# A change to a kernel

A Trainium2 kernel in raw Bass. Each change is traced through the code before it is run; then its result is given, and at the end why.

## The inputs

The reference program's inputs, by name, type and shape:

~~~text
x: float32 [3327, 256]
adj: float32 [3327, 3327]
L0_gnn_W1: float32 [64, 256]
L0_gnn_W2: float32 [64, 64]
L0_gnn_W3: float32 [64, 256]
L0_gnn_U1: float32 [2, 256, 256]
L0_gnn_U2: float32 [2, 256, 256]
L0_gnn_ln_g: float32 [256]
L0_gnn_ln_b: float32 [256]
L0_ffn_gamma: float32 [256]
L0_ffn_beta: float32 [256]
L0_ffn_Wr: float32 [256, 8]
L0_ffn_br: float32 [8]
L0_ffn_W1: float32 [8, 256, 512]
L0_ffn_b1: float32 [8, 512]
L0_ffn_W2: float32 [8, 512, 256]
L0_ffn_b2: float32 [8, 256]
~~~

## The kernel

This version passes the check below. Parts that the changes do not touch are left out, as marked.

~~~python
import concourse.bass as bass
from concourse import mybir
from contextlib import ExitStack
F32 = mybir.dt.float32
I32 = mybir.dt.int32
ALU = mybir.AluOpType
AX = mybir.AxisListType
ACT = mybir.ActivationFunctionType
P = 128
N = 3327
T = -(-N // P)
NP = T * P
LAST = N - (T - 1) * P
D = 256
DK = D // P
DA = 64
TOP_P = 0.9
EPS = 1e-5
CH = 512
CHUNKS = [(c, min(CH, NP - c)) for c in range(0, NP, CH)]
G8 = 8
NC8 = T * G8
WIN0 = 32
WIN = 64
HALVINGS = 3
AIM = 0.3 * WIN
TOP = 16.5
LN16 = 2.772588722239781
MAGIC = 12582912.0
HALF = T // 2
GROUPS = [(g, min(4, T - g)) for g in range(0, T, 4)]
E8 = 8
HID = 512
HC = HID // P
def run_turns(eng, turn):
# ... lines 36 to 40 left out
    for k in range(T - 2, T + 2):
        turn(k, k % 2)
def there(i):
    return not isinstance(i, int) or 0 <= i < T
def reach(eng, semaphore, value):
    if not isinstance(value, int) or value > 0:
        eng.wait_ge(semaphore, value)
def build(nc, a, out):
    ctx = ExitStack()
    with ctx:
        gnn = ctx.enter_context(ExitStack())
        def sb(name, shape, dt=F32):
            return gnn.enter_context(nc.sbuf_tensor(name, shape, dt))
        def sb2(name, shape, dt=F32):
            return ctx.enter_context(nc.sbuf_tensor(name, shape, dt))
        def pb(name, cols=512):
            return ctx.enter_context(nc.psum_tensor(name, [P, cols], F32))
        def sem(name):
            return ctx.enter_context(nc.semaphore(name))
        h_dram = nc.dram_tensor("h_dram", (P, T, D), F32, kind="Internal").ap()
        X0 = sb("X0", [P, T, D + 1])
        Xf1 = sb("Xf1", [P, T, D + 1])
        Xa1 = sb("Xa1", [P, T, D])
        QK = sb("QK", [P, NP])
# ... lines 65 to 85 left out
        wq_ps, wq_ok, xn_ok, xt_ps, xt_ok, qk_ps, qk_ok, c1 = (sem(n) for n in (
            "wq_ps", "wq_ok", "xn_ok", "xt_ps", "xt_ok", "qk_ps", "qk_ok", "c1"))
        xall = Xf1[:, :, 0:D]
        with nc.Block() as block:
            @block.sync
            def _(sp):
                sp.dma_start(xall, a["x"].rearrange("(t p) d -> p t d", p=P)).then_inc(x_in, 16)
                sp.dma_start(W1[:, :], a["W1"]).then_inc(w_in, 16)
                sp.dma_start(W2T[:, :], a["W2T"]).then_inc(w_in, 16)
                sp.dma_start(WqkT[:, :, 0:DA], a["W3T"].rearrange("(k p) n -> p k n", p=P)).then_inc(w_in, 16)
                sp.dma_start(U1T[:, :, :, :], a["U1T"].rearrange("s (k p) n -> p s k n", p=P)).then_inc(w_in, 16)
                sp.dma_start(U2T[:, :, :, :], a["U2T"].rearrange("s (k p) n -> p s k n", p=P)).then_inc(w_in, 16)
                sp.wait_ge(w_in, 80)
            @block.gpsimd
            def _(pool):
                pool.memset(ident[:, :], 0.0).then_inc(id0, 1)
                pool.wait_ge(id0, 1)
                pool.affine_select(out=ident[:, :], in_=ident[:, :], compare_op=ALU.not_equal, fill=1.0,
                                   base=0, pattern=[[-1, P]], channel_multiplier=1).then_inc(id1, 1)
            @block.vector
            def _(dve):
                dve.memset(X0[:, :, D:D + 1], 1.0)
                dve.wait_ge(x_in, 16)
                for t in range(T):
                    last = dve.bn_stats(stat[:, t, :], xall[:, t, :])
                last.then_inc(c1, 1)
                dve.wait_ge(c1, 1)
                for t in range(T):
                    last = dve.bn_aggr(mv[:, t, :], stat[:, t, :])
                last.then_inc(c1, 1)
                dve.wait_ge(c1, 2)
                dve.tensor_scalar(rstd[:, :], mv[:, :, 1], EPS, None, ALU.add).then_inc(st_ok, 1)
                dve.wait_ge(sq_ok, 1)
                dve.reciprocal(rstd[:, :], rstd[:, :]).then_inc(c1, 1)
                dve.wait_ge(wq_ps, 1)
                dve.tensor_copy(WqkT[:, :, DA:P], psM[:, 0:P].rearrange("p (k n) -> p k n", k=DK)).then_inc(wq_ok, 1)
                dve.wait_ge(c1, 3)
                for t in range(T):
                    dve.tensor_scalar(X0[:, t, 0:D], xall[:, t, :], mv[:, t, 0:1], rstd[:, t:t + 1],
                                      ALU.subtract, ALU.mult).then_inc(xn_ok, 1)
                dve.wait_ge(xn_ok, T)
                dve.memset(Xf1[:, :, D:D + 1], 1.0)
            @block.scalar
            def _(act):
                act.wait_ge(st_ok, 1)
                act.activation(rstd[:, :], rstd[:, :], ACT.Sqrt).then_inc(sq_ok, 1)
                for t in range(T):
                    act.wait_ge(xt_ps, t + 1)
                    if t >= 1:
                        act.wait_ge(qk_ps, t)
                    act.copy(xT[:, 0:DK, :], psT[t % 2][:, 0:D].rearrange("p (k n) -> p k n", k=DK)).then_inc(xt_ok, 1)
                    act.wait_ge(qk_ps, t + 1)
                    act.copy(QK[:, t * P:(t + 1) * P], psL[t % 2][:, 0:P]).then_inc(qk_ok, 1)
            @block.tensor
            def _(pe):
                pe.wait_ge(w_in, 80)
                for k in range(DK):
                    last = pe.matmul(psM[:, k * DA:(k + 1) * DA], W1[:, k * P:(k + 1) * P], W2T[:, :],
                                     start=True, stop=True)
                last.then_inc(wq_ps, 1)
                pe.wait_ge(id1, 1)
                pe.wait_ge(wq_ok, 1)
                for t in range(T):
                    pe.wait_ge(xn_ok, t + 1)
                    if t >= 2:
                        pe.wait_ge(xt_ok, t - 1)
                    for k in range(DK):
                        last = pe.transpose(psT[t % 2][:, k * P:(k + 1) * P], X0[:, t, k * P:(k + 1) * P], ident[:, :])
                    last.then_inc(xt_ps, 1)
                    pe.wait_ge(xt_ok, t + 1)
                    if t >= 2:
                        pe.wait_ge(qk_ok, t - 1)
                    for k in range(DK):
                        last = pe.matmul(psL[t % 2][:, 0:P], WqkT[:, k, :], xT[:, k, :], start=(k == 0), stop=(k == DK - 1))
                    last.then_inc(qk_ps, 1)
        L = sb("L", [P, NP])
        E = sb("E", [P, 2, NP])
        M = sb("M", [P, NP])
        adj = sb("adj", [P, 2, HALF, P])
        AT = sb("AT", [P, 2, 4, P])
        CL = sb("CL", [P, 2, NC8])
        CE = sb("CE", [P, 2, NC8])
        U = sb("U", [P, WIN])
# ... lines 169 to 172 left out
        S = sb("S", [P, 2])
        st = sb("st", [P, 4])
        new = sb("new", [P, 4])
        und = sb("und", [P, 4], I32)
        hiF = sb("hiF", [P, 2])
        tF = sb("tF", [P, 2])
        loF = sb("loF", [P, 2])
        sm = sb("sm", [P, 16])
        gei = sb("gei", [P, 2], I32)
        fl = sb("fl", [P, 32])
        flT = sb("flT", [P, 32])
        fr = sb("fr", [P, 1])
        fg = sb("fg", [1, 4])
        open_i = sb("open_i", [1, 1], I32)
        sinv = sb("sinv", [P, 2])
        rinv = sb("rinv", [P, 1])
        hx = sb("hx", [P, 2, D])
        def step(s):
            Xf, Xa = (X0, X0) if s == 0 else (Xf1, Xa1)
            qk = QK if s == 0 else QKn
            adj_in = [sem(f"adj_in{h}_{s}") for h in range(2)]
            hx_in = [sem(f"hx_in{h}_{s}") for h in range(2)]
            (adj_used, qw_ok, lg_ps, lg_ev, cl_ok, e_ok, a_ok, t_ps,
             t_ev, at_used, xw_ok, xt_ps, xt_ok, z_ps, h_ok, h_out, ce_ok, ch, g_ok, pch, probe_ok, probed, probed0, s_ok) = (
                sem(f"{name}_{s}") for name in (
                    "adj_used", "qw_ok", "lg_ps", "lg_ev", "cl_ok", "e_ok", "a_ok", "t_ps",
                    "t_ev", "at_used", "xw_ok", "xt_ps", "xt_ok", "z_ps", "h_ok", "h_out", "ce_ok", "ch", "g_ok", "pch", "probe_ok", "probed", "probed0", "s_ok"))
            NCH = len(CHUNKS)
            NG = len(GROUPS)
            with nc.Block() as block:
                @block.sync
                def _(sp):
                    for h in range(2):
                        sp.dma_start(adj[:, h, :, :], a["adjT"][0, :, h * HALF:(h + 1) * HALF, :]).then_inc(adj_in[h], 16)
                    with sp.Fori(1, T) as i:
                        for h in range(2):
                            free = sp.snap(i * 2 - 1 + h)
                            src = a["adjT"][bass.ds(i, 1), :, h * HALF:(h + 1) * HALF, :]
                            sp.wait_ge(adj_used, free)
                            sp.dma_start(adj[:, h, :, :], src.rearrange("a p j n -> p (a j) n")).then_inc(adj_in[h], 16)
                @block.gpsimd
                def _(pool):
                    n = [0]
                    def link(ins):
                        n[0] += 1
                        ins.then_inc(pch, 1)
                        pool.wait_ge(pch, n[0])
                    q = lambda k: pm[:, k:k + 1]
                    def guess(i, p):
                        TG, LT, GE = q(0), q(1), q(2)
                        pool.sem_clear(pch)
                        n[0] = 0
                        pool.wait_ge(s_ok, 1)
                        pool.sem_clear(s_ok)
                        pool.tensor_scalar(TG, SG[:, 0:1], TOP_P, None, ALU.mult)
                        pool.tensor_scalar(loG[:, 1:2], SG[:, 0:1], 0.95, None, ALU.mult)
                        pool.memset(tb[:, 0:1], TOP)
                        pool.memset(hiG[:, 1:2], 0.0)
                        link(pool.tensor_scalar(q(3), SG[:, 0:1], (1 - TOP_P) * 0.9 / NP, None, ALU.mult))
                        pool.tensor_copy(hiG[:, 0:1], tb[:, 0:1].bitcast(I32))
                        link(pool.tensor_copy(loG[:, 0:1], q(3).bitcast(I32)))
                        for r in range(HALVINGS):
                            link(pool.tensor_tensor(q(3), hiG[:, 0:1], loG[:, 0:1], ALU.add))
                            pool.tensor_scalar(tG[:, 0:1], q(3), 0.5, None, ALU.mult)
                            link(pool.tensor_scalar(tb[:, 0:1].bitcast(I32), q(3), 0.5, None, ALU.mult))
                            pool.tensor_scalar(ntb[:, 0:1], tb[:, 0:1], -1.0, None, ALU.mult).then_inc(probe_ok, 1)
                            pool.wait_ge(probed0, 1)
                            pool.sem_clear(probed0)
                            pool.wait_ge(probed, 1)
                            pool.sem_clear(probed)
                            link(pool.tensor_scalar(q(4), pr[:, 1:2], float(N), 0.5, ALU.add, ALU.mult))
                            link(pool.tensor_tensor(q(4), q(4), tb[:, 0:1], ALU.mult))
                            link(pool.tensor_tensor(tG[:, 1:2], q(4), pr[:, 0:1], ALU.add))
                            pool.tensor_scalar(LT, tG[:, 1:2], TG, None, ALU.is_lt)
                            pool.tensor_scalar(GE, tG[:, 1:2], TG, None, ALU.is_ge)
                            pool.tensor_tensor(dG[:, 0:2], tG[:, :], loG[:, :], ALU.subtract)
                            link(pool.tensor_tensor(dG[:, 2:4], tG[:, :], hiG[:, :], ALU.subtract))
                            pool.tensor_scalar(dG[:, 0:2], dG[:, 0:2], GE, None, ALU.mult)
                            link(pool.tensor_scalar(dG[:, 2:4], dG[:, 2:4], LT, None, ALU.mult))
                            pool.tensor_tensor(loG[:, :], loG[:, :], dG[:, 0:2], ALU.add)
                            link(pool.tensor_tensor(hiG[:, :], hiG[:, :], dG[:, 2:4], ALU.add))
                        link(pool.tensor_copy(tb[:, 0:1].bitcast(I32), hiG[:, 0:1]))
                        pool.tensor_tensor(q(5), loG[:, 1:2], hiG[:, 1:2], ALU.subtract)
                        pool.tensor_tensor(q(6), loG[:, 0:1], hiG[:, 0:1], ALU.subtract)
                        pool.tensor_tensor(q(4), TG, hiG[:, 1:2], ALU.subtract)
                        link(pool.tensor_scalar(q(3), tb[:, 0:1], AIM, None, ALU.mult))
                        pool.memset(q(7), -1.0)
                        pool.tensor_scalar(q(5), q(5), 1e-9, None, ALU.max)
                        link(pool.tensor_tensor(q(4), q(4), q(3), ALU.subtract))
                        link(pool.tensor_tensor(q(5), q(5), q(7), ALU.pow))
                        link(pool.tensor_tensor(q(4), q(4), q(5), ALU.mult))
                        link(pool.tensor_scalar(q(4), q(4), 0.0, 0.98, ALU.max, ALU.min))
                        link(pool.tensor_tensor(q(4), q(4), q(6), ALU.mult))
                        link(pool.tensor_tensor(q(4), q(4), hiG[:, 0:1], ALU.add))
                        pool.tensor_copy(aimed[:, p:p + 1].bitcast(I32), q(4)).then_inc(g_ok, 1)
                    def put(i, p):
                        dst = h_dram[:, bass.ds(i, 1), :]
                        pool.wait_ge(h_ok, i + 1)
                        pool.dma_start(dst, hb[:, p:p + 1, :]).then_inc(h_out, 16)
                    if s == 0:
                        with pool.Fori(0, T // 2) as m:
                            put(m * 2, 0)
                            put(m * 2 + 1, 1)
                    else:
                        for p in range(2):
                            pool.dma_start(hx[:, p:p + 1, :], h_dram[:, p:p + 1, :]).then_inc(hx_in[p], 16)
                        guess(0, 0)
                        guess(1, 1)
                        guess(2, 0)
                        with pool.Fori(0, T // 2 - 2) as m:
                            for p in range(2):
                                put(m * 2 + p, p)
                                pool.dma_start(hx[:, p:p + 1, :], h_dram[:, bass.ds(m * 2 + 2 + p, 1), :]).then_inc(hx_in[p], 16)
                                guess(m * 2 + 3 + p, 1 - p)
                        put(T - 4, 0)
                        pool.dma_start(hx[:, 0:1, :], h_dram[:, T - 2:T - 1, :]).then_inc(hx_in[0], 16)
                        guess(T - 1, 1)
                        put(T - 3, 1)
                        pool.dma_start(hx[:, 1:2, :], h_dram[:, T - 1:T, :]).then_inc(hx_in[1], 16)
                        put(T - 2, 0)
                        put(T - 1, 1)
                    pool.wait_ge(h_out, 16 * T)
                @block.tensor
                def _(pe):
                    def turned(i, p, g):
                        g0, n = GROUPS[g]
                        reach(pe, t_ev, i * NG + g - 1)
                        for y in range(n):
                            last = pe.transpose(psT[(p * NG + g) % 2][:, y * P:(y + 1) * P],
                                                E[:, p, (g0 + y) * P:(g0 + y + 1) * P], ident[:, :])
                        last.then_inc(t_ps, 1)
                    def attend(i, p, between):
                        pe.wait_ge(a_ok, i + 1)
                        turned(i, p, 0)
                        for g, (g0, n) in enumerate(GROUPS):
                            if g + 1 < NG:
                                turned(i, p, g + 1)
                            if g == 1:
                                between()
                            pe.wait_ge(t_ev, i * NG + g + 1)
                            if g == 0:
                                reach(pe, xw_ok, i)
                            for y in range(n):
                                jt = g0 + y
                                last = pe.matmul(psA[:, 0:D], AT[:, (p * NG + g) % 2, y, :], Xa[:, jt, 0:D],
                                                 start=(jt == 0), stop=(jt == T - 1))
                            last.then_inc(at_used, 1)
                    def post_turn(i, p):
                        pe.wait_ge(xw_ok, i + 1)
                        reach(pe, h_ok, i)
                        for y in range(4):
                            last = pe.transpose(psM[:, y * P:(y + 1) * P], xw[:, p, y // 2, (y % 2) * P:(y % 2 + 1) * P],
                                                ident[:, :])
                        last.then_inc(xt_ps, 1)
                    def post_products(i):
                        pe.wait_ge(xt_ok, i + 1)
                        for y in range(4):
                            w = U1T if y < 2 else U2T
                            last = pe.matmul(psM[:, 0:D], xT[:, y, :], w[:, s, y % 2, :], start=(y == 0), stop=(y == 3))
                        if s == 0:
                            for k in range(DK):
                                last = pe.matmul(psM[:, D:D + P], WqkT[:, k, :], xT[:, 2 + k, :], start=(k == 0), stop=(k == 1))
                        last.then_inc(z_ps, 1)
                    def diffuse(i, p):
                        reach(pe, xw_ok, i - 1)
                        for h in range(2):
                            pe.wait_ge(adj_in[h], i * 16 + 16)
# ... lines 340 to 344 left out
                    def logits(i, p):
                        pe.wait_ge(qw_ok, i + 1)
                        for c, (c0, w) in enumerate(CHUNKS):
                            reach(pe, lg_ev, i * NCH + c - 1)
                            pe.matmul(psL[(p * NCH + c) % 2][:, 0:w], qw[:, p, :], qk[0:DA, c0:c0 + w],
                                      start=True, stop=True).then_inc(lg_ps, 1)
                    def turn(k, p):
                        if there(k - 2):
                            post_turn(k - 2, p)
                        if there(k - 1):
                            attend(k - 1, 1 - p, lambda: post_products(k - 2) if there(k - 2) else None)
                        elif there(k - 2):
                            post_products(k - 2)
                        if there(k):
                            diffuse(k, p)
                        if there(k + 2):
                            logits(k + 2, p)
                    run_turns(pe, turn)
                @block.scalar
                def _(act):
                    def candidates(i, p):
                        act.wait_ge(cl_ok, i + 1)
                        act.activation(CE[:, p, :], CL[:, p, :], ACT.Exp, bias=nm[:, p:p + 1]).then_inc(ce_ok, 1)
                    def exponentials(i, p):
                        act.wait_ge(cl_ok, i + 1)
                        reach(act, t_ps, (i - 1) * NG)
                        act.activation(E[:, p, 0:N], L[:, 0:N], ACT.Exp, bias=nm[:, p:p + 1],
                                       accum_out=S[:, p:p + 1]).then_inc(e_ok, 1)
                    def probe(i, p):
                        act.wait_ge(e_ok, i + 1)
                        act.copy(SG[:, 0:1], S[:, p:p + 1]).then_inc(s_ok, 1)
                        for r in range(HALVINGS):
                            act.wait_ge(probe_ok, i * HALVINGS + r + 1)
                            act.activation(QK[:, 0:N], E[:, p, 0:N], ACT.Relu, bias=ntb[:, 0:1],
                                           accum_out=pr[:, 0:1]).then_inc(probed0, 1)
                            act.activation(X0[:, :, :].rearrange("p t d -> p (t d)")[:, 0:N], E[:, p, 0:N], ACT.Sign, bias=ntb[:, 0:1],
                                           accum_out=pr[:, 1:2]).then_inc(probed, 1)
                    def take_logits(i, p):
                        act.copy(qw[:, p, :], qk[DA:P, bass.ds(i * P, P)]).then_inc(qw_ok, 1)
                        if there(i - 1):
                            act.wait_ge(e_ok, i)
                        for c, (c0, w) in enumerate(CHUNKS):
                            act.wait_ge(lg_ps, i * NCH + c + 1)
                            act.copy(L[:, c0:c0 + w], psL[(p * NCH + c) % 2][:, 0:w]).then_inc(lg_ev, 1)
                    def take_turned(i, p, g):
                        g0, n = GROUPS[g]
                        gb = (p * NG + g) % 2
                        act.wait_ge(t_ps, i * NG + g + 1)
                        reach(act, at_used, i * NG + g - 1)
                        act.copy(AT[:, gb, 0:n, :], psT[gb][:, 0:n * P].rearrange("p (y n) -> p y n", y=n)).then_inc(t_ev, 1)
                    def take_rows(i):
                        act.wait_ge(xt_ps, i + 1)
                        reach(act, z_ps, i)
                        act.copy(xT[:, :, :], psM[:, :].rearrange("p (y n) -> p y n", y=4)).then_inc(xt_ok, 1)
                    def turn(k, p):
                        if there(k - 2):
                            take_rows(k - 2)
                        if there(k - 1):
                            for g in range(NG):
                                take_turned(k - 1, 1 - p, g)
                        if there(k + 1):
                            if s == 0:
                                candidates(k + 1, 1 - p)
                            exponentials(k + 1, 1 - p)
                            if s == 1:
                                probe(k + 1, 1 - p)
                        if there(k + 2):
                            take_logits(k + 2, p)
                    run_turns(act, turn)
                @block.vector
                def _(dve):
                    n = [0]
                    def link(ins):
                        n[0] += 1
                        ins.then_inc(ch, 1)
                        dve.wait_ge(ch, n[0])
                    def fresh():
                        dve.sem_clear(ch)
                        n[0] = 0
                    c = lambda k: sm[:, k:k + 1]
                    def largest(i, p):
                        fresh()
                        dve.wait_ge(lg_ev, (i + 1) * NCH)
                        link(dve.memset(c(15), 0.0))
                        if s == 0:
                            for t in range(T):
                                w = P if t < T - 1 else LAST
                                last = dve.max(CL[:, p, t * G8:(t + 1) * G8], L[:, t * P:t * P + w])
                            link(last)
                            link(dve.tensor_reduce(c(15), CL[:, p, :], AX.X, ALU.max))
                        else:
                            link(dve.tensor_reduce(c(15), L[:, 0:N], AX.X, ALU.max))
                        dve.tensor_scalar(nm[:, p:p + 1], c(15), -1.0, LN16, ALU.mult, ALU.add).then_inc(cl_ok, 1)
                    def window(C, W, TT, Fh):
                        link(dve.tensor_reduce(c(1), C[:, G8 - 1:NC8:G8], AX.X, ALU.max))
                        for r in range(W // G8):
                            link(dve.max(U[:, r * G8:(r + 1) * G8], C))
                            if r < W // G8 - 1:
                                link(dve.match_replace(C, U[:, r * G8:(r + 1) * G8], C, 0.0))
                        link(dve.tensor_tensor_scan(cum[:, 0:W], ones[:, 0:W], U[:, 0:W], Fh, ALU.mult, ALU.add))
                        link(dve.scalar_tensor_tensor(wv[:, 0:W], cum[:, 0:W], TT, U[:, 0:W], ALU.is_ge, ALU.mult))
                        dve.tensor_reduce(c(2), wv[:, 0:W], AX.X, ALU.max)
                        link(dve.tensor_tensor(c(3), U[:, W - 1:W], c(1), ALU.max))
                        dve.tensor_tensor(new[:, 3:4], c(2), c(3), ALU.is_le)
                        link(dve.tensor_tensor(new[:, 0:1], c(2), c(3), ALU.max))
                        link(dve.scalar_tensor_tensor(wv[:, 0:W], U[:, 0:W], new[:, 0:1], U[:, 0:W], ALU.is_gt, ALU.mult,
                                                      accum_out=c(4)))
                        link(dve.scalar_tensor_tensor(wv[:, 0:W], U[:, 0:W], new[:, 0:1], U[:, 0:W], ALU.is_ge, ALU.mult,
                                                      accum_out=c(5)))
                        link(dve.tensor_scalar(new[:, 1:3], sm[:, 4:6], Fh, None, ALU.add))
# ... lines 455 to 462 left out
                    def still():
                        return dve.value_load(open_i[0:1, 0:1])
# ... lines 465 to 492 left out
                    def select(i, p):
                        TT = c(0)
# ... lines 495 to 504 left out
                        else:
                            dve.wait_ge(g_ok, i + 1)
                            dve.tensor_copy(tF[:, 0:1], aimed[:, p:p + 1])
                            dve.memset(hiF[:, 0:1], TOP)
# ... lines 509 to 514 left out
                        with dve.While(still):
                            fresh()
                            for _ in range(HALVINGS):
# ... lines 518 to 520 left out
                                link(dve.scalar_tensor_tensor(M[:, :], E[:, p, :], tF[:, 0:1], E[:, p, :],
                                                              ALU.is_ge, ALU.mult, accum_out=tF[:, 1:2]))
                                bracket(TT)
                            link(dve.scalar_tensor_tensor(c(6), hiF[:, 0:1], -AIM, TT, ALU.mult, ALU.add))
                            dve.tensor_tensor(c(7), loF[:, 1:2], hiF[:, 1:2], ALU.subtract)
                            link(dve.tensor_tensor(c(6), c(6), hiF[:, 1:2], ALU.subtract))
                            link(dve.tensor_scalar(c(7), c(7), 1e-9, None, ALU.max))
                            link(dve.reciprocal(c(7), c(7)))
                            link(dve.tensor_tensor(c(6), c(6), c(7), ALU.mult))
                            link(dve.tensor_scalar(c(6), c(6), 0.0, 0.98, ALU.max, ALU.min))
                            link(dve.tensor_copy(c(8), hiF[:, 0:1].bitcast(I32)))
                            link(dve.scalar_tensor_tensor(c(7), loF[:, 0:1].bitcast(I32), 1.0, c(8), ALU.mult, ALU.subtract))
                            dve.tensor_tensor(c(9), c(6), c(7), ALU.mult)
                            link(dve.tensor_scalar(c(7), c(7), -512.0, None, ALU.is_ge))
                            link(dve.scalar_tensor_tensor(geo[:, 0:1], c(6), 0.0, c(7), ALU.is_le, ALU.max))
                            link(dve.tensor_tensor(tF[:, 0:1].bitcast(I32), c(8), c(9), ALU.add))
                            link(dve.copy_predicated(tF[:, 0:1], geo[:, 0:1], hiF[:, 0:1]))
                            below(p, TT)
                            any_row(st[:, 3:4])
                        fresh()
                    def keep(i, p):
                        TT, v, Fg, Fe = c(0), st[:, 0:1], st[:, 1:2], st[:, 2:3]
                        dve.tensor_tensor(c(2), Fe, Fg, ALU.subtract)
                        dve.tensor_tensor(c(3), TT, Fg, ALU.subtract)
                        link(dve.reciprocal(c(1), v))
                        link(dve.tensor_scalar(sm[:, 2:4], sm[:, 2:4], c(1), None, ALU.mult))
                        dve.tensor_scalar(c(10), c(2), MAGIC, -MAGIC, ALU.add, ALU.add)
                        link(dve.tensor_scalar(c(4), c(3), MAGIC, -MAGIC, ALU.add, ALU.add))
                        dve.tensor_scalar(c(10), c(10), 1.0, None, ALU.max)
                        link(dve.tensor_tensor(c(5), c(3), c(4), ALU.is_gt))
                        link(dve.tensor_tensor(c(4), c(4), c(5), ALU.add))
                        link(dve.scalar_tensor_tensor(c(4), c(4), 1.0, c(10), ALU.max, ALU.min))
                        dve.tensor_tensor(c(5), c(10), c(4), ALU.subtract)
                        link(dve.scalar_tensor_tensor(c(8), c(4), v, Fg, ALU.mult, ALU.add))
                        link(dve.scalar_tensor_tensor(c(8), S[:, p:p + 1], 1e-12, c(8), ALU.mult, ALU.max))
                        link(dve.reciprocal(sinv[:, p:p + 1], c(8)))
                        any_row(c(5))
                        with dve.If(still()):
# ... lines 559 to 562 left out
                            link(dve.tensor_scalar(M[:, :], E[:, p, :], v, c(5), ALU.is_equal, ALU.mult))
                            link(dve.scalar_tensor_tensor(E[:, p, :], E[:, p, :], v, E[:, p, :], ALU.is_ge, ALU.mult))
                            dve.tensor_tensor(E[:, p, :], E[:, p, :], M[:, :], ALU.subtract).then_inc(a_ok, 1)
                        with dve.Else():
                            dve.scalar_tensor_tensor(E[:, p, :], E[:, p, :], v, E[:, p, :],
                                                     ALU.is_ge, ALU.mult).then_inc(a_ok, 1)
                        fresh()
                    def rows(i, p):
                        dve.wait_ge(adj_used, i * 2 + 2)
                        link(dve.tensor_scalar(rinv[:, :], psR[p][:, D:D + 1], 1.0, None, ALU.add))
                        link(dve.reciprocal(rinv[:, :], rinv[:, :]))
                        link(dve.tensor_tensor(xw[:, p, 0, :], psR[p][:, 0:D],
                                               Xf[:, bass.ds(i, 1), 0:D].rearrange("p a d -> p (a d)"), ALU.add))
                        link(dve.tensor_scalar(xw[:, p, 0, :], xw[:, p, 0, :], rinv[:, :], None, ALU.mult))
                        dve.wait_ge(at_used, i * NG + NG)
                        dve.tensor_scalar(xw[:, p, 1, :], psA[:, 0:D], sinv[:, p:p + 1], None, ALU.mult).then_inc(xw_ok, 1)
                        if s == 0:
                            dve.wait_ge(xw_ok, i + 1)
                            dve.tensor_copy(Xf1[:, bass.ds(i, 1), 0:D], xw[:, p, 0:1, :])
                            dve.tensor_copy(Xa1[:, bass.ds(i, 1), :], xw[:, p, 1:2, :])
                    def sums(i, p):
                        if s == 0:
                            prev = X0[:, bass.ds(i, 1), 0:D].rearrange("p a d -> p (a d)")
                        else:
                            dve.wait_ge(hx_in[p], (i - p) * 8 + 16)
                            prev = hx[:, p, :]
                        reach(dve, h_out, i * 16)
                        dve.wait_ge(z_ps, i + 1)
                        if s == 0:
                            dve.tensor_copy(QKn[:, bass.ds(i * P, P)], psM[:, D:D + P])
                        dve.tensor_tensor(hb[:, p, :], psM[:, 0:D], prev, ALU.add).then_inc(h_ok, 1)
                    def turn(k, p):
                        if there(k + 1):
                            largest(k + 1, 1 - p)
                        if there(k):
                            select(k, p)
                            keep(k, p)
                        if there(k - 1):
                            rows(k - 1, 1 - p)
                        if there(k - 2):
                            sums(k - 2, p)
                    dve.memset(zer[:, :], 0.0)
                    dve.memset(ones[:, :], 1.0)
                    dve.memset(fl[:, :], 0.0)
                    link(dve.memset(E[:, :, N:NP], 0.0))
                    run_turns(dve, turn)
        zer = sb("zer", [P, 1])
        geo = sb("geo", [P, 2], I32)
        tS = sb("tS", [P, 2])
        pm = sb("pm", [P, 8])
        tb = sb("tb", [P, 1])
        loG = sb("loG", [P, 2])
        hiG = sb("hiG", [P, 2])
        tG = sb("tG", [P, 2])
        dG = sb("dG", [P, 4])
        SG = sb("SG", [P, 1])
        ntb = sb("ntb", [P, 1])
        pr = sb("pr", [P, 2])
        aimed = sb("aimed", [P, 2])
        step(0)
        step(1)
        gnn.close()
        xr = sb2("xr", [P, T, D])
        xn = sb2("xn", [P, T, D])
        xnT = sb2("xnT", [P, DK, NP])
        W1e = sb2("W1e", [P, DK, E8, HID])
        W2e = sb2("W2e", [P, HC, E8, D])
        b1T = sb2("b1T", [P, E8, HC])
        b2s = sb2("b2s", [E8, D])
        vec = sb2("vec", [P, 4, D])
        wr = sb2("wr", [P, DK, E8])
        brs = sb2("brs", [P, E8])
        idn = sb2("idn", [P, P])
        stat2 = sb2("stat2", [P, T, 6])
        mv2 = sb2("mv2", [P, T, 2])
        r1 = sb2("r1", [P, T])
        r2 = sb2("r2", [P, T])
        rl = sb2("rl", [P, T, E8])
# ... lines 641 to 646 left out
        with nc.Block() as block:
            @block.sync
            def _(sp):
                sp.dma_start(xn[:, :, :], h_dram).then_inc(f_h, 16)
                sp.dma_start(xr[:, :, :], a["x"].rearrange("(t p) d -> p t d", p=P)).then_inc(f_x, 16)
                sp.dma_start(vec[:, :, :], a["vec"]).then_inc(f_v, 16)
                sp.dma_start(wr[:, :, :], a["Wr"].rearrange("(k p) e -> p k e", p=P)).then_inc(f_v, 16)
                sp.dma_start(brs[:, :], a["br"]).then_inc(f_v, 16)
                sp.dma_start(b2s[:, :], a["b2"]).then_inc(f_v, 16)
                sp.dma_start(b1T[:, :, :], a["b1T"]).then_inc(f_v, 16)
                sp.dma_start(W1e[:, :, :, :], a["W1e"]).then_inc(f_w, 16)
                sp.dma_start(W2e[:, :, :, :], a["W2e"]).then_inc(f_w, 16)
                sp.wait_ge(f_w, 32)
            @block.gpsimd
            def _(pool):
                pool.memset(idn[:, :], 0.0).then_inc(i0, 1)
                pool.wait_ge(i0, 1)
                pool.affine_select(out=idn[:, :], in_=idn[:, :], compare_op=ALU.not_equal, fill=1.0,
                                   base=0, pattern=[[-1, P]], channel_multiplier=1).then_inc(i1, 1)
            @block.vector
            def _(dve):
                n = [0]
                q = [0]
                def link(ins):
                    n[0] += 1
                    ins.then_inc(f_c, 1)
                    dve.wait_ge(f_c, n[0])
                def over_tiles(k):
                    return vec[:, k:k + 1, :].to_broadcast([P, T, D])
                def moments(src):
                    for t in range(T):
                        last = dve.bn_stats(stat2[:, t, :], src[:, t, :])
                    link(last)
                    for t in range(T):
                        last = dve.bn_aggr(mv2[:, t, :], stat2[:, t, :])
                    link(last)
                def rsqrt(r, var):
                    q[0] += 1
                    dve.tensor_scalar(r[:, :], var, EPS, None, ALU.add).then_inc(f_sq, 1)
                    dve.wait_ge(f_sqd, q[0])
                    link(dve.reciprocal(r[:, :], r[:, :]))
                def centre(dst, src, r):
                    for t in range(T):
                        last = dve.tensor_scalar(dst[:, t, :], src[:, t, :], mv2[:, t, 0:1], r[:, t:t + 1],
                                                 ALU.subtract, ALU.mult)
                    link(last)
                dve.wait_ge(f_h, 16)
# ... lines 694 to 708 left out
                link(dve.tensor_tensor(xn[:, :, :], xn[:, :, :], over_tiles(2), ALU.mult))
                dve.tensor_tensor(xn[:, :, :], xn[:, :, :], over_tiles(3), ALU.add).then_inc(f_xn, 1)
                dve.wait_ge(f_rp, 1)
                link(dve.tensor_tensor(rl[:, :, :], banks[4][:, 0:T * E8].rearrange("p (t e) -> p t e", e=E8),
# ... lines 713 to 716 left out
                link(dve.tensor_tensor(wf[:, :, :], rl[:, :, :], top[:, :, 0:1].to_broadcast([P, T, E8]), ALU.subtract))
                dve.tensor_tensor(rl[:, :, :], rl[:, :, :], top[:, :, 1:2].to_broadcast([P, T, E8]), ALU.is_ge).then_inc(f_rl, 1)
                dve.wait_ge(f_rl, 1)
                dve.wait_ge(f_ex, 1)
# ... lines 721 to 725 left out
                for t in range(T):
                    dve.wait_ge(f_bp, t + 1)
                    dve.tensor_tensor(xr[:, t, :], banks[6 + t % 2][:, 0:D], xr[:, t, :], ALU.add).then_inc(f_be, 1)
                dve.wait_ge(f_be, T)
            @block.scalar
            def _(act):
                for k, r in enumerate((r1, r1, r2)):
                    act.wait_ge(f_sq, k + 1)
                    act.activation(r[:, :], r[:, :], ACT.Sqrt).then_inc(f_sqd, 1)
                for g in range(T // 2):
                    act.wait_ge(f_tp, g + 1)
                    act.copy(xnT[:, :, g * 2 * P:(g + 1) * 2 * P],
                             banks[g % 4][:, :].rearrange("p (k n) -> p k n", k=DK)).then_inc(f_te, 1)
                act.wait_ge(f_rl, 1)
                act.activation(wf[:, :, :], wf[:, :, :], ACT.Exp).then_inc(f_ex, 1)
                for t in range(T):
                    act.wait_ge(f_wtp, t + 1)
                    act.copy(wT[:, t, :], banks[5][0:E8, (t % 4) * P:(t % 4 + 1) * P]).then_inc(f_wte, 1)
            @block.tensor
            def _(pe):
                pe.wait_ge(i1, 1)
                pe.wait_ge(f_xn, 1)
                for g in range(T // 2):
                    if g >= 4:
                        pe.wait_ge(f_te, g - 3)
                    for k in range(DK):
                        for u in range(2):
                            last = pe.transpose(banks[g % 4][:, (k * 2 + u) * P:(k * 2 + u + 1) * P],
                                                xn[:, 2 * g + u, k * P:(k + 1) * P], idn[:, :])
                    last.then_inc(f_tp, 1)
                for t in range(T):
                    pe.wait_ge(f_te, t // 2 + 1)
                    for k in range(DK):
                        last = pe.matmul(banks[4][:, t * E8:(t + 1) * E8], xnT[:, k, t * P:(t + 1) * P], wr[:, k, :],
                                         start=(k == 0), stop=(k == DK - 1))
                last.then_inc(f_rp, 1)
                pe.wait_ge(f_wf, 1)
                for t in range(T):
                    if t >= 4:
                        pe.wait_ge(f_wte, t - 3)
                    pe.transpose(banks[5][0:E8, (t % 4) * P:(t % 4 + 1) * P], wf[:, t, :], idn[:, :]).then_inc(f_wtp, 1)
                    pe.wait_ge(f_wte, t + 1)
                    if t >= 2:
                        pe.wait_ge(f_be, t - 1)
                    pe.matmul(banks[6 + t % 2][:, 0:D], wT[:, t, :], b2s[:, :], start=True, stop=True).then_inc(f_bp, 1)
        G = sb2("G", [P, 2, HC, 2 * P])
# ... lines 772 to 774 left out
        (h_psd, g_ok, y_psd, y_ok, ob_ok, o_done0, xc) = (sem(f"g_{k}") for k in range(7))
        NB = T // 2
        with nc.Block() as block:
            @block.tensor
            def _(pe):
                def up(m, e):
                    k8 = m * E8 + e
                    if not (isinstance(m, int) and e < 2):
                        pe.wait_ge(g_ok, k8 - 1)
                    for c in range(HC):
                        for k in range(DK):
                            last = pe.matmul(banks[2 * (e % 2) + c // 2][:, (c % 2) * 2 * P:(c % 2 + 1) * 2 * P],
                                             W1e[:, k, e, c * P:(c + 1) * P], xnT[:, k, bass.ds(m * 2 * P, 2 * P)],
                                             start=(k == 0), stop=(k == DK - 1))
                    last.then_inc(h_psd, 1)
                def down(m, e):
                    k8 = m * E8 + e
                    pe.wait_ge(g_ok, k8 + 1)
                    if not (isinstance(m, int) and e < 2):
                        pe.wait_ge(y_ok, k8 - 1)
                    for u in range(2):
                        for c in range(HC):
                            last = pe.matmul(banks[4 + e % 2][:, u * D:(u + 1) * D], G[:, e % 2, c, u * P:(u + 1) * P],
                                             W2e[:, c, e, :], start=(c == 0), stop=(c == HC - 1))
                    last.then_inc(y_psd, 1)
                def pair(m):
                    up(m, 0)
                    for e in range(E8):
                        if e + 1 < E8:
                            up(m, e + 1)
                        down(m, e)
                pair(0)
                with pe.Fori(1, NB) as m:
                    pair(m)
            @block.scalar
            def _(act):
                def pair(m):
                    for e in range(E8):
                        k8 = m * E8 + e
                        act.wait_ge(h_psd, k8 + 1)
                        if not (isinstance(m, int) and e < 2):
                            act.wait_ge(y_psd, k8 - 1)
                        for c in range(HC):
                            last = act.activation(G[:, e % 2, c, :], banks[2 * (e % 2) + c // 2][:, (c % 2) * 2 * P:(c % 2 + 1) * 2 * P],
                                                  ACT.Gelu, bias=b1T[:, e, c:c + 1])
                        last.then_inc(g_ok, 1)
                pair(0)
                with act.Fori(1, NB) as m:
                    pair(m)
            @block.vector
            def _(dve):
                ws = wfs
                def pair(m):
                    dve.tensor_copy(ws[:, :, :], wf[:, bass.ds(m * 2, 2), :])
                    dve.tensor_copy(acc[:, :, :], xr[:, bass.ds(m * 2, 2), :]).then_inc(xc, 1)
                    dve.wait_ge(xc, m + 1)
                    for e in range(E8):
                        k8 = m * E8 + e
                        dve.wait_ge(y_psd, k8 + 1)
                        for u in range(2):
                            dst = acc[:, u, :]
                            last = dve.scalar_tensor_tensor(dst, banks[4 + e % 2][:, u * D:(u + 1) * D], ws[:, u, e:e + 1],
                                                            acc[:, u, :], ALU.mult, ALU.add)
                            if e < E8 - 1 and u == 1:
                                last.then_inc(y_ok, 1)
                        if e < E8 - 1:
                            dve.wait_ge(y_ok, k8 + 1)
                    last.then_inc(y_ok, 1)
                    dve.wait_ge(y_ok, m * E8 + E8)
                    if not (isinstance(m, int)):
                        dve.wait_ge(o_done0, m * 16)
                    dve.tensor_copy(ob[:, 0, :, :], acc[:, :, :]).then_inc(ob_ok, 1)
                    dve.wait_ge(ob_ok, m + 1)
                pair(0)
                with dve.Fori(1, NB) as m:
                    pair(m)
            @block.sync
            def _(sp):
                with sp.Fori(0, NB - 1) as m:
                    r0 = sp.snap(m * 2 * P)
                    sp.wait_ge(ob_ok, m + 1)
                    sp.dma_start(out[bass.ds(r0, 2 * P), :].rearrange("(u p) d -> p u d", u=2), ob[:, 0, :, :]).then_inc(o_done0, 16)
                sp.wait_ge(ob_ok, NB)
                sp.dma_start(out[(NB - 1) * 2 * P:(NB - 1) * 2 * P + P, :], ob[:, 0, 0, :]).then_inc(o_done0, 16)
                sp.dma_start(out[(NB - 1) * 2 * P + P:N, :], ob[0:LAST, 0, 1, :]).then_inc(o_done0, 16)
                sp.wait_ge(o_done0, 16 * (NB + 1))
_OUT = ((N, D), "float32")
def kernel(**inputs):
# ... lines 863 to 888 left out
    for k, v in lay.items():
        v = np.ascontiguousarray(v)
        arrays[f"in_{k}"] = v
        aps[k] = nc.dram_tensor(f"in_{k}", v.shape, _mybir.dt.from_np(v.dtype), kind="ExternalInput").ap()
    o = nc.dram_tensor("out_0", _OUT[0], _mybir.dt.from_np(np.dtype(_OUT[1])), kind="ExternalOutput").ap()
# ... lines 894 to 897 left out
~~~

## The check

Each version is built for the chip and then run in the instruction-level simulator with its race detector on. The run must end, and the outputs must be finite and agree with the reference within bounds. A version can fail by a data race, a semaphore race, a deadlock, NaN or inf, wrong values, a read of memory that it has not written, or a refusal by the build. The simulator fills memory that was never written with NaN and refuses most reads of bytes that still belong to an earlier tile.

## Change 1, to the kernel above

~~~diff
--- before.py
+++ after.py
@@ -193,10 +193,10 @@
             adj_in = [sem(f"adj_in{h}_{s}") for h in range(2)]
             hx_in = [sem(f"hx_in{h}_{s}") for h in range(2)]
             (adj_used, qw_ok, lg_ps, lg_ev, cl_ok, e_ok, a_ok, t_ps,
-             t_ev, at_used, xw_ok, xt_ps, xt_ok, z_ps, h_ok, h_out, ce_ok, ch, g_ok, pch, probe_ok, probed, probed0, s_ok) = (
+             t_ev, at_used, xw_ok, xt_ps, xt_ok, z_ps, h_ok, h_out, ce_ok, ch, g_ok, pch, probe_ok, probed, probed0, s_ok, last_ok, lasted) = (
                 sem(f"{name}_{s}") for name in (
                     "adj_used", "qw_ok", "lg_ps", "lg_ev", "cl_ok", "e_ok", "a_ok", "t_ps",
-                    "t_ev", "at_used", "xw_ok", "xt_ps", "xt_ok", "z_ps", "h_ok", "h_out", "ce_ok", "ch", "g_ok", "pch", "probe_ok", "probed", "probed0", "s_ok"))
+                    "t_ev", "at_used", "xw_ok", "xt_ps", "xt_ok", "z_ps", "h_ok", "h_out", "ce_ok", "ch", "g_ok", "pch", "probe_ok", "probed", "probed0", "s_ok", "last_ok", "lasted"))
             NCH = len(CHUNKS)
             NG = len(GROUPS)
             with nc.Block() as block:
@@ -219,38 +219,52 @@
                         pool.wait_ge(pch, n[0])
                     q = lambda k: pm[:, k:k + 1]
                     def guess(i, p):
-                        TG, LT, GE = q(0), q(1), q(2)
+                        TG, LT, GE, B, W = q(0), q(1), q(2), q(8), q(9)
                         pool.sem_clear(pch)
                         n[0] = 0
                         pool.wait_ge(s_ok, 1)
                         pool.sem_clear(s_ok)
                         pool.tensor_scalar(TG, SG[:, 0:1], TOP_P, None, ALU.mult)
+                        pool.tensor_scalar(B, SG[:, 0:1], 1 - TOP_P, None, ALU.mult)
                         pool.tensor_scalar(loG[:, 1:2], SG[:, 0:1], 0.95, None, ALU.mult)
                         pool.memset(tb[:, 0:1], TOP)
                         pool.memset(hiG[:, 1:2], 0.0)
                         link(pool.tensor_scalar(q(3), SG[:, 0:1], (1 - TOP_P) * 0.9 / NP, None, ALU.mult))
                         pool.tensor_copy(hiG[:, 0:1], tb[:, 0:1].bitcast(I32))
                         link(pool.tensor_copy(loG[:, 0:1], q(3).bitcast(I32)))
+                        link(pool.tensor_tensor(q(3), hiG[:, 0:1], loG[:, 0:1], ALU.add))
+                        pool.tensor_scalar(tG[:, 0:1], q(3), 0.5, None, ALU.mult)
+                        pool.tensor_scalar(tb[:, 0:1].bitcast(I32), q(3), 0.5, None, ALU.mult).then_inc(probe_ok, 1)
+                        link(pool.tensor_tensor(W, loG[:, 0:1], hiG[:, 0:1], ALU.subtract))
                         for r in range(HALVINGS):
-                            link(pool.tensor_tensor(q(3), hiG[:, 0:1], loG[:, 0:1], ALU.add))
-                            pool.tensor_scalar(tG[:, 0:1], q(3), 0.5, None, ALU.mult)
-                            link(pool.tensor_scalar(tb[:, 0:1].bitcast(I32), q(3), 0.5, None, ALU.mult))
-                            pool.tensor_scalar(ntb[:, 0:1], tb[:, 0:1], -1.0, None, ALU.mult).then_inc(probe_ok, 1)
-                            pool.wait_ge(probed0, 1)
-                            pool.sem_clear(probed0)
-                            pool.wait_ge(probed, 1)
-                            pool.sem_clear(probed)
-                            link(pool.tensor_scalar(q(4), pr[:, 1:2], float(N), 0.5, ALU.add, ALU.mult))
-                            link(pool.tensor_tensor(q(4), q(4), tb[:, 0:1], ALU.mult))
-                            link(pool.tensor_tensor(tG[:, 1:2], q(4), pr[:, 0:1], ALU.add))
-                            pool.tensor_scalar(LT, tG[:, 1:2], TG, None, ALU.is_lt)
-                            pool.tensor_scalar(GE, tG[:, 1:2], TG, None, ALU.is_ge)
+                            mass = tG[:, 1:2]
+                            if r < HALVINGS - 1:
+                                link(pool.tensor_scalar(W, W, 0.5, None, ALU.mult))
+                                link(pool.tensor_scalar(q(6), W, -0.5, tG[:, 0:1], ALU.mult, ALU.add))
+                                pool.wait_ge(probed0, 1)
+                                pool.sem_clear(probed0)
+                                pool.wait_ge(probed, 1)
+                                pool.sem_clear(probed)
+                                link(pool.tensor_scalar(q(4), pr[:, 1:2], float(N), 0.5, ALU.add, ALU.mult))
+                                link(pool.tensor_scalar(q(4), q(4), tb[:, 0:1], pr[:, 0:1], ALU.mult, ALU.subtract))
+                                link(pool.tensor_scalar(q(5), q(4), B, W, ALU.is_gt, ALU.mult))
+                                pool.tensor_scalar(tb[:, 0:1].bitcast(I32), q(5), q(6), None,
+                                                   ALU.add).then_inc(probe_ok if r < HALVINGS - 2 else last_ok, 1)
+                                link(pool.tensor_tensor(mass, SG[:, 0:1], q(4), ALU.subtract))
+                            else:
+                                pool.wait_ge(lasted, 1)
+                                pool.sem_clear(lasted)
+                                link(pool.tensor_copy(mass, m3[:, 0:1]))
+                            pool.tensor_scalar(LT, mass, TG, None, ALU.is_lt)
+                            pool.tensor_scalar(GE, mass, TG, None, ALU.is_ge)
                             pool.tensor_tensor(dG[:, 0:2], tG[:, :], loG[:, :], ALU.subtract)
                             link(pool.tensor_tensor(dG[:, 2:4], tG[:, :], hiG[:, :], ALU.subtract))
                             pool.tensor_scalar(dG[:, 0:2], dG[:, 0:2], GE, None, ALU.mult)
                             link(pool.tensor_scalar(dG[:, 2:4], dG[:, 2:4], LT, None, ALU.mult))
                             pool.tensor_tensor(loG[:, :], loG[:, :], dG[:, 0:2], ALU.add)
                             link(pool.tensor_tensor(hiG[:, :], hiG[:, :], dG[:, 2:4], ALU.add))
+                            if r < HALVINGS - 1:
+                                link(pool.tensor_tensor(tG[:, 0:1], q(5), q(6), ALU.add))
                         link(pool.tensor_copy(tb[:, 0:1].bitcast(I32), hiG[:, 0:1]))
                         pool.tensor_tensor(q(5), loG[:, 1:2], hiG[:, 1:2], ALU.subtract)
                         pool.tensor_tensor(q(6), loG[:, 0:1], hiG[:, 0:1], ALU.subtract)
@@ -281,16 +295,14 @@
                         guess(2, 0)
                         with pool.Fori(0, T // 2 - 2) as m:
                             for p in range(2):
+                                guess(m * 2 + 3 + p, 1 - p)
                                 put(m * 2 + p, p)
                                 pool.dma_start(hx[:, p:p + 1, :], h_dram[:, bass.ds(m * 2 + 2 + p, 1), :]).then_inc(hx_in[p], 16)
-                                guess(m * 2 + 3 + p, 1 - p)
-                        put(T - 4, 0)
-                        pool.dma_start(hx[:, 0:1, :], h_dram[:, T - 2:T - 1, :]).then_inc(hx_in[0], 16)
                         guess(T - 1, 1)
-                        put(T - 3, 1)
-                        pool.dma_start(hx[:, 1:2, :], h_dram[:, T - 1:T, :]).then_inc(hx_in[1], 16)
-                        put(T - 2, 0)
-                        put(T - 1, 1)
+                        for i in range(T - 4, T):
+                            put(i, i % 2)
+                            if i + 2 < T:
+                                pool.dma_start(hx[:, i % 2:i % 2 + 1, :], h_dram[:, i + 2:i + 3, :]).then_inc(hx_in[i % 2], 16)
                     pool.wait_ge(h_out, 16 * T)
                 @block.tensor
                 def _(pe):
@@ -373,11 +385,11 @@
                     def probe(i, p):
                         act.wait_ge(e_ok, i + 1)
                         act.copy(SG[:, 0:1], S[:, p:p + 1]).then_inc(s_ok, 1)
-                        for r in range(HALVINGS):
-                            act.wait_ge(probe_ok, i * HALVINGS + r + 1)
-                            act.activation(QK[:, 0:N], E[:, p, 0:N], ACT.Relu, bias=ntb[:, 0:1],
+                        for r in range(HALVINGS - 1):
+                            act.wait_ge(probe_ok, i * (HALVINGS - 1) + r + 1)
+                            act.activation(QK[:, 0:N], E[:, p, 0:N], ACT.Relu, bias=tb[:, 0:1], scale=-1.0,
                                            accum_out=pr[:, 0:1]).then_inc(probed0, 1)
-                            act.activation(X0[:, :, :].rearrange("p t d -> p (t d)")[:, 0:N], E[:, p, 0:N], ACT.Sign, bias=ntb[:, 0:1],
+                            act.activation(X0[:, :, :].rearrange("p t d -> p (t d)")[:, 0:N], E[:, p, 0:N], ACT.Sign, bias=tb[:, 0:1], scale=-1.0,
                                            accum_out=pr[:, 1:2]).then_inc(probed, 1)
                     def take_logits(i, p):
                         act.copy(qw[:, p, :], qk[DA:P, bass.ds(i * P, P)]).then_inc(qw_ok, 1)
@@ -591,6 +603,11 @@
                         if s == 0:
                             dve.tensor_copy(QKn[:, bass.ds(i * P, P)], psM[:, D:D + P])
                         dve.tensor_tensor(hb[:, p, :], psM[:, 0:D], prev, ALU.add).then_inc(h_ok, 1)
+                    def last_probe(i, p):
+                        dve.wait_ge(last_ok, i + 1)
+                        link(dve.memset(c(14), 0.0))
+                        dve.scalar_tensor_tensor(M[:, :], E[:, p, :], tb[:, 0:1], E[:, p, :],
+                                                 ALU.is_ge, ALU.mult, accum_out=m3[:, 0:1]).then_inc(lasted, 1)
                     def turn(k, p):
                         if there(k + 1):
                             largest(k + 1, 1 - p)
@@ -601,6 +618,8 @@
                             rows(k - 1, 1 - p)
                         if there(k - 2):
                             sums(k - 2, p)
+                        if s == 1 and there(k + 1):
+                            last_probe(k + 1, 1 - p)
                     dve.memset(zer[:, :], 0.0)
                     dve.memset(ones[:, :], 1.0)
                     dve.memset(fl[:, :], 0.0)
@@ -609,14 +628,14 @@
         zer = sb("zer", [P, 1])
         geo = sb("geo", [P, 2], I32)
         tS = sb("tS", [P, 2])
-        pm = sb("pm", [P, 8])
+        pm = sb("pm", [P, 10])
         tb = sb("tb", [P, 1])
         loG = sb("loG", [P, 2])
         hiG = sb("hiG", [P, 2])
         tG = sb("tG", [P, 2])
         dG = sb("dG", [P, 4])
         SG = sb("SG", [P, 1])
-        ntb = sb("ntb", [P, 1])
+        m3 = sb("m3", [P, 1])
         pr = sb("pr", [P, 2])
         aimed = sb("aimed", [P, 2])
         step(0)
~~~

### Trace

1. Hunks in order.
 - Two semaphores, `last_ok` and `lasted`, are added per step.
 - `guess` gains `B` = q(8) and `W` = q(9). Rounds 0 and 1 compute the next threshold ahead of the bracket update, and round 2 takes its mass from `m3`. `SG` is now also read inside rounds 0 and 1.
 - The Pool order puts `guess(m*2+3+p)` before `put(m*2+p)`, and the tail is rewritten.
 - The scalar engine's `probe` runs two rounds with `bias=tb, scale=-1.0`.
 - The vector engine gains `last_probe`, writing `c(14)`, `M` and `m3`, at the end of a turn.
 - `pm` grows to 10 columns, `ntb` goes, and `m3` comes. The growth is a few bytes per partition.

2. Counts of `probe_ok`. Each guess increments it once before the loop and once at r=0, because `r < HALVINGS - 2` is 0 < 1. At r=1 the increment goes to `last_ok`. Act waits for `i * 2 + r + 1`: 1 and 2 for i=0, 21 and 22 for i=10, 51 and 52 for i=25. Twenty-six guesses give 52. `last_ok` gives one per guess and the vector engine waits for i+1. The counts agree.

3. Threshold arithmetic. Relu(tb - E) sums to R, and Sign(tb - E) sums to below minus above. Hence (sign + N) * 0.5 is the count below, and count * tb - R is the mass below the threshold. `mass = SG - q(4)` is then the mass above. Initially W = lo - hi, and it is halved. q(6) = t - W/2 lies above t by a quarter bracket. If the low mass exceeds B = 0.1 S, q(5) = W lowers this to a quarter bracket below t. That is the right direction, since a mass above less than 0.9 S makes `LT` true and moves hi to t. At r=1, W is halved again and the same holds. The values are sound, up to fp32 rounding of the integer patterns.

4. Operands. `tensor_scalar` on Pool takes [P,1] pointer scalars that are all fp32 here, and every tile is in SBUF. q(9) fits in the 10 columns. B is written before the first link and read after several. `m3` is written by `last_probe` before `lasted` rises, and Pool reads it after `wait_ge(lasted, 1)`. Nothing unwritten is read.

5. Does `tb` get overwritten under a reader? At r=0 Pool rewrites it after waiting for `probed0` and `probed`, and after the linked q(4) has read it. At r=1 the same two waits stand before the write. The vector engine reads that value after `last_ok`, and the next write, from `hiG`, follows `wait_ge(lasted, 1)`. Pool's own reads of `tb` come after act has seen `probe_ok` and answered. All are closed.

6. Can the new Pool order deadlock? guess(i) needs `last_probe(i)`, in vector turn i-1. put(i) follows guess(i+3), whose `last_probe(i+3)` stands in turn i+2, just after sums(i). sums(i) needs the row loaded after put(i-2), which follows guess(i+1), served by turn i. It also needs `h_out` at i*16, whose newest put is put(i-1), after guess(i+2), served by turn i+1. select(i+2) in turn i+2 needs guess(i+2), also from turn i+1. For i=0 the first two hx loads stand ahead of all guesses. At the tail the loop makes 11 trips, doing guesses 3 to 24 and puts 0 to 21. Then come guess(25), puts 22 to 25, and loads of rows 24 and 25. No cycle appears. The body of `run_turns` is partly left out, but its printed last turns fit.

7. Is `hx[:, p]` rewritten too soon? Row i+2 is loaded after `wait_ge(h_ok, i + 1)` in put(i), so sums(i) has read it. Closed.

8. `last_probe` beside its neighbours. `M` was last read in keep, and in turns with rows there are links between; in turn 0 the link on `memset(c(14))` stands between them. The next use of `M` is in select(i), after g_ok, which follows `lasted`. E[:, p] of row i is rewritten by exponentials(i+2), which waits for `t_ps` at (i+1)*NG. That needs a_ok of row i, hence keep(i), hence g_ok of row i. `ch` is cleared by the next `fresh()` after the link has been waited for. `m3` of row i+1 is written after `last_ok` of guess(i+1), which Pool issues after its copy of row i's value was linked. All hold.

9. Clears. `s_ok` is cleared before guess(i) raises `probe_ok`, and act must see `probe_ok` before it can raise `s_ok` for i+1. `lasted` is cleared before Pool raises the next `last_ok`. No increment can slip under a clear.

10. Now `SG`, with its single slot. Formerly Pool read it only at the head of guess, before the first `probe_ok`. Act waited on later `probe_ok` values before leaving the probe, so the next `act.copy(SG[:, 0:1], S[:, p:p + 1])` was behind those reads. Now Pool reads it again at r=1:
 `pool.tensor_scalar(tb..., q(5), q(6), ...).then_inc(... last_ok, 1)`
 `link(pool.tensor_tensor(mass, SG[:, 0:1], q(4), ALU.subtract))`
 The read comes after the increment of `last_ok`. What holds act back from writing row i+1's sum?

11. Act's path for i=0. Act raises `probed` for round 1 and leaves probe(0), since there is no third round. It does take_logits(1), then in turn 0 exponentials(1), which waits for `cl_ok` >= 2 and for no positive `t_ps`. Then probe(1) waits for its own `e_ok` and copies into `SG`. `cl_ok` = 2 comes from largest(1), at the start of vector turn 0. Before it stands last_probe(0), which waited for `last_ok` >= 1. That increment belongs to the `tb` write, one instruction before the `SG` read. The vector engine waits for nothing Pool does later until g_ok in select(0), after largest(1).

12. Could another chain cover a middle row, i=10? Act's turn 10 has take_rows(8), waiting on rows(8) from vector turn 9, and take_turned(9), waiting on keep(9), also in turn 9. Both precede last_probe(10). exponentials(11) adds `t_ps` 10*NG (attend(9)) and `cl_ok` 12. `h_ok` and `h_out` values reachable there come from sums(7) or earlier. `lasted` is waited on only by Pool. So no wait leads from Pool's r=1 read of `SG` in guess(10) to act's copy for row 11. `probe_ok` for row 11 is waited for only after that copy.

13. Is the gap harmless in time? The vector pass over E and the maximum search normally take far longer than one [P,1] Pool operation. However, the Trainium skill's architecture page says engines run in parallel and synchronise only through semaphores, so duration is not an order. A read on Pool and a write on ScalarE of the same 4 bytes per partition stay unordered. The r=0 read is different: it is linked before round 1's clears and before `last_ok`, so it is covered.

14. Weighing. Counts, arithmetic, the queue order and the new buffers hold. The one open place is `SG`: Pool's read at r=1 against act's next copy, on every row but the last. Values would most likely be right in simulated time, but the race detector should report the pair. The forecast is a data race on `SG`; the remaining doubt is whether the detector judges by semaphores or by overlap in time.

Verdict before the run: it fails with a data race (chance of passing: 20 in 100).

### Result

The version failed with a data race.

~~~text
RaceCondition: Single-core race (core 0)
WRITE(SG) without proper synchronization with prior op READ(SG) which is Pool instruction #71, but this WRITE is only synchronized with Pool instructions through #70.
Prior Instruction I-4146 :  PL TensorTensor out=[dt.float32@tG_set+1:[[2, 128], [1, 1]]] in=[dt.float32@SG_set:[[1, 128], [1, 1]], dt.float32@pm_set+4:[[10, 128], [1, 1]]] op=AluOpType.subtract  update:S[pch_1]++1
Current Instruction I-5698 : ACT TensorCopy wait:S[e_ok_1]>=2 out=[dt.float32@SG_set:[[1, 128], [1, 1]]] in=[dt.float32@S_set+1:[[2, 128], [1, 1]]]  update:S[s_ok_1]++1
~~~

## Trying a fix

Steps 10 to 12 found this fault. The message's prior READ(SG), Pool #71, is the `mass` subtraction; the ACT TensorCopy waiting for `e_ok_1` >= 2 is covered through #70, the `tb` write. The repair puts that read, completed, ahead of `last_ok`.

~~~diff
--- before.py
+++ after.py
@@ -249,7 +249,7 @@
                                 link(pool.tensor_scalar(q(4), q(4), tb[:, 0:1], pr[:, 0:1], ALU.mult, ALU.subtract))
                                 link(pool.tensor_scalar(q(5), q(4), B, W, ALU.is_gt, ALU.mult))
+                                link(pool.tensor_tensor(mass, SG[:, 0:1], q(4), ALU.subtract))
                                 pool.tensor_scalar(tb[:, 0:1].bitcast(I32), q(5), q(6), None,
                                                    ALU.add).then_inc(probe_ok if r < HALVINGS - 2 else last_ok, 1)
-                                link(pool.tensor_tensor(mass, SG[:, 0:1], q(4), ALU.subtract))
                             else:
                                 pool.wait_ge(lasted, 1)
~~~

The linked subtraction now completes before `last_ok`, which reaches the next `SG` copy through `last_probe`, `largest` and `cl_ok`. No count or tile size changes. The `tb` write loses the link right behind it, but the linked `dG` operations follow before q(5) or q(6) is rewritten, and the next `tb` write waits for its readers. The main risk is a second race hidden behind this one, perhaps at left-out lines. Chance of passing: 88 in 100.

The patched version passed the check.

The run confirms that the race is gone and that no other fault shows in the check; the patched version was not run on a chip. The patch cures the fault. It gives up a little of the early request: `probe_ok` at r=0 and `last_ok` now follow the linked subtraction. At r=0 step 13 had already found the read covered. A column of `pm`, filled from `SG` beside `B`, could have served instead; that was not run.

## Why change 1 failed

The rule, that accesses by two engines which nothing orders are a fault when one of them writes, comes from the message; the Trainium skill's architecture page likewise says that engines synchronise only through semaphores. Before the change all reads of `SG` preceded the first `probe_ok`, which the scalar engine awaited before leaving `probe`. Harm on a chip is not run: Pool would have to lag behind long vector work, and the damage would be a wrong mass in the guess of a starting threshold, whose later correction is partly left out.

The trace in hindsight. The forecast was right, and by the reported cause. Step 11 decided it, and step 12 extended it to row 10. Steps 6, 11 and 12 rest partly on `run_turns`, whose body is left out, and steps 6 and 8 on partly printed `select` and `keep`. One sentence of step 5 is too wide: the copy of `tb` into `hiG` at the head of `guess` comes before that guess's first `probe_ok`, so no answer of the scalar engine to that guess precedes it; Pool's own links order it, and the step's conclusion stands. The doubt in step 14 is settled: the check judged by semaphores here, not by overlap in time. The pass of the patched version also leaves no fault that the check sees in the new Pool order, the counts or the `M` and `m3` accesses.

To carry over. When a pipelined computation issues its next request early, list every operand still read after that increment, and check that the engine overwriting each such operand waits, directly or through other engines, for an increment that shows those reads complete.
